# A change to a kernel

A Trainium2 kernel in raw Bass. Each change is traced through the code before it is run; then its result is given, and at the end why.

## The inputs

The reference program's inputs, by name, type and shape:

~~~text
x: float32 [4, 512, 128]
ctx_1024: float32 [4, 32, 128]
L0_xattn_wq: float32 [128, 128]
L0_xattn_bq: float32 [128]
L0_xattn_wk: float32 [128, 128]
L0_xattn_bk: float32 [128]
L0_xattn_wv: float32 [128, 128]
L0_xattn_bv: float32 [128]
L0_xattn_wo: float32 [128, 128]
L0_xattn_bo: float32 [128]
L0_ffn_Wr: float32 [128, 8]
L0_ffn_br: float32 [8]
L0_ffn_W_up: float32 [4, 128, 341]
L0_ffn_b_up: float32 [4, 341]
L0_ffn_W_down: float32 [8, 341, 128]
L0_ffn_b_down: float32 [8, 128]
L1_xattn_Wq: float32 [128, 128]
L1_xattn_Wkv: float32 [256, 128]
L1_xattn_Wout: float32 [128, 128]
L1_ffn_W1: float32 [8, 512, 128]
L1_ffn_b1: float32 [8, 512]
L1_ffn_W2: float32 [8, 128, 512]
L1_ffn_b2: float32 [8, 128]
~~~

## The kernel

This version passes the check below. Parts that the changes do not touch are left out, as marked.

~~~python
from contextlib import ExitStack
import numpy as np
import concourse.bass as bass
from concourse import mybir
B, SEQ, D = 4, 512, 128
KV = 32
P = 128
N_TOK = B * SEQ
TILES = N_TOK // P
TPB = SEQ // P
HEADS = (16, 8)
EXPERTS, GROUPS = 8, 4
CAP = N_TOK // EXPERTS
HALVES = CAP // P
# ... lines 15 to 34 left out
KEEP_ROUTER = 2
# ... lines 36 to 40 left out
ROUTED, SEARCHED = 3, 5
# ... lines 42 to 44 left out
PER = SPARSE // PARTS
# ... lines 46 to 64 left out
W_Q, W_QS, W_K, W_KS, W_V, W_O = range(6)
class Chain:
    def __init__(self, engine, semaphore):
        self.engine, self.semaphore, self.count = engine, semaphore, 0
    def step(self, instruction):
        instruction.then_inc(self.semaphore, 1)
        self.count += 1
    def settle(self):
        self.engine.wait_ge(self.semaphore, self.count)
def build(nc, ins, out):
    with ExitStack() as ctx:
        def sb(name, shape, dt=F32):
            return ctx.enter_context(nc.sbuf_tensor(name, shape, dt))
        def sem(name):
            return ctx.enter_context(nc.semaphore(name))
        bank = [ctx.enter_context(nc.psum_tensor(f"bank{i}", [P, 512], F32)) for i in range(8)]
        TX = bank[0]
        ring = bank[1:4]
        score_bank = bank[4:6]
        ctx_bank, sum_bank = bank[6], bank[7]
        q1_bank = ctx_bank, sum_bank
        last_ctx, last_sum = ring[0], ring[1]
        w21_bank = TX, ring[2], score_bank[0]
        fin_bank = ring[2], ctx_bank, score_bank[0], ring[0]
# ... lines 89 to 102 left out
        def ksum(name):
            return csum[:, CSUM[name][0]:CSUM[name][1]]
        def k16(name):
            return c16[:, C16[name][0]:C16[name][1]]
        w_att = [sb(f"w_att{a}", [P, 6, D]) for a in range(2)]
# ... lines 108 to 124 left out
        x_mid = sb("x_mid", [P, TILES, D])
        x_add = sb("x_add", [P, TILES, D])
        xn = sb("xn", [P, TILES, D])
# ... lines 128 to 130 left out
        rstd = sb("rstd", [P, TILES])
# ... lines 132 to 150 left out
        recip = sb("recip", [P, SEQ])
        recip_few = sb("recip_few", [P, P])
        att_t = [sb(f"att_t{i}", [P, SEQ]) for i in range(2)]
# ... lines 154 to 216 left out
        class Attention:
            def __init__(self, a):
# ... lines 219 to 246 left out
                self.recip_ready = sem(f"recip_ready_{a}")
                self.spread_psum = sem(f"spread_psum_{a}")
                self.spread_ready = sem(f"spread_ready_{a}")
                self.att_ready = sem(f"att_ready_{a}")
                self.out_psum = sem(f"out_psum_{a}")
                self.resid_done = sem(f"resid_done_{a}")
        att = [Attention(0), Attention(1)]
# ... lines 254 to 277 left out
        x3c_ready = sem("x3c_ready")
        fin_psum, fin_copied, fin_pool, fin_ready = (
            sem("fin_psum"), sem("fin_copied"), sem("fin_pool"), sem("fin_ready"))
# ... lines 281 to 286 left out
        def wait_tokens_early(engine, n, b, j=TPB - 1):
# ... lines 288 to 294 left out
        def wait_tokens_late(engine, n, b, j=TPB - 1):
# ... lines 296 to 301 left out
        def _(sp):
            def get(dst, src, name):
                sp.dma_start(dst, src).then_inc(load[name], 16)
# ... lines 305 to 331 left out
            for b in range(B):
                span = slice(TPB * b, TPB * (b + 1))
                wait_tokens_late(sp, 1, b)
                sp.dma_start(tok(dispatch)[:, span, 0:D], xn[:, span, :]).then_inc(dispatched[0], 16)
# ... lines 336 to 342 left out
            def quarter(dst, i, b, landed):
                sp.dma_start(dst, tok(y[i])[:, TPB * b:TPB * (b + 1), :]).then_inc(landed, 16)
# ... lines 345 to 358 left out
            for b in range(B):
                if b < 2:
                    sp.wait_ge(fin_pool, b + 1)
                else:
                    sp.wait_ge(fin_ready, TPB * (b - 1))
                sp.dma_start(out[:, TPB * b:TPB * (b + 1), :], xn[:, TPB * b:TPB * (b + 1), :]).then_inc(stored, 16)
            sp.wait_ge(stored, 16 * B)
        def pe_transpose_context(pe, L):
            pe.wait_ge(load["ctx"], 16)
            pe.wait_ge(load["c32_first"], 16)
            nc.tensor.transpose(score_bank[0][:, 0:P], ctx_rows[:, :], k32("ident")).then_inc(L.ctx_psum, 1)
        def pe_project_keys(pe, L):
            W = w_att[L.a]
            pe.wait_ge(load["w_att0" if L.a == 0 else "att1"], 16 * (1 + L.a))
            pe.wait_ge(att[0].ctx_t_ready, 1)
            keys = ctx_t[:, :, 0, :]
            nc.tensor.matmul(L.k_bank[:, 0:P], W[:, W_K, :], keys, start=True, stop=True)
            nc.tensor.matmul(L.k_bank[:, P:2 * P], W[:, W_KS, :], keys, start=True, stop=True).then_inc(L.k_psum, 1)
        def pe_project_values(pe, L):
            for b in range(B):
                last = nc.tensor.matmul(L.v_bank[:, b * P:(b + 1) * P], ctx_t[:, b, :, :], w_att[L.a][:, W_V, :],
# ... lines 380 to 384 left out
        def dve_rotate_keys(dve, chain, L):
# ... lines 386 to 391 left out
            if L.a == 0:
                chain.step(nc.vector.scalar_tensor_tensor(k_a[:, :, :], kp, b_col[:, 2:3], cos, ALU.add, ALU.mult))
                chain.step(nc.vector.scalar_tensor_tensor(k_b[:, :, :], ks, b_col[:, 3:4], sin, ALU.add, ALU.mult))
            else:
                chain.step(nc.vector.tensor_tensor(k_a[:, :, :], kp, cos, ALU.mult))
                chain.step(nc.vector.tensor_tensor(k_b[:, :, :], ks, sin, ALU.mult))
            chain.settle()
            nc.vector.tensor_tensor(k_rot[:, :, :], k_a[:, :, :], k_b[:, :, :], ALU.add).then_inc(L.k_rot_ready, 1)
# ... lines 400 to 403 left out
        def dve_values(dve, L):
# ... lines 405 to 408 left out
            nc.vector.tensor_tensor(v_bd[:, :, :], vp, mask, ALU.mult).then_inc(L.v_bd_ready, 1)
        def four_heads(engine, L):
            o = k_bd[:, :, :].rearrange("p b (h k) -> p b h k", h=4)
            return engine.tensor_tensor(o, k_rot[:, :, None, :].to_broadcast([P, B, 4, KV]),
                                        k32(f"four{L.a}")[:, None, :, None].to_broadcast([P, B, 4, KV]), ALU.mult)
        def spread_keys(engine, L, b):
            o = k_bdr[:, b, 0:L.heads * KV].rearrange("p (h k) -> p h k", h=L.heads)
            return engine.tensor_tensor(o, k_rot[:, b:b + 1, :].to_broadcast([P, L.heads, KV]),
                                        k32(f"head{L.a}")[:, :, None].to_broadcast([P, L.heads, KV]), ALU.mult)
        def pe_transpose_tokens(pe, n, b, dst):
            for j in range(TPB):
                (wait_tokens_late if n % 2 else wait_tokens_early)(pe, n, b, j)
                last = nc.tensor.transpose(dst[:, j * P:(j + 1) * P], xn[:, TPB * b + j, :], k32("ident"))
            last.then_inc(xn_psum[n], 1)
# ... lines 423 to 436 left out
        def q_product(L, b, i, dst):
            rhs = xn_t[:, TPB * b:TPB * (b + 1), :].rearrange("p j t -> p (j t)")
            return nc.tensor.matmul(dst[:, :], w_att[L.a][:, (W_Q, W_QS)[i], :], rhs, start=True, stop=True)
# ... lines 440 to 442 left out
        def pe_max_scores(pe, L, b, i):
            width = L.heads * KV
            per = 512 // width
            dst = pe_fill(pe, L, use_max(L, b) + i)
            pe.wait_ge(L.qr_ready, b + 1)
            for k in range(per):
                j = i * per + k
                last = nc.tensor.matmul(dst[:, k * width:(k + 1) * width], q_tr[b % 2][:, j * P:(j + 1) * P],
                                        k_bdr[:, b, 0:width], start=True, stop=True)
            last.then_inc(L.ring_filled, 1)
        def pe_transpose_maxima(pe, L, n, b):
# ... lines 454 to 457 left out
            mt = TX[:, :].bitcast(BF16)
# ... lines 459 to 461 left out
        def pe_scores(pe, L, b, g):
# ... lines 463 to 469 left out
            rows_g = slice(g * L.cols, (g + 1) * L.cols)
            nc.tensor.matmul(score_bank[v % 2][:, :], k_bd[rows_g, b, :], q_t[b % 2][rows_g, :],
                             start=True, stop=False)
        def pe_subtract_maxima(pe, L, b, g):
            if g == 0:
                pe.wait_ge(L.m_t_ready, b + 1)
            nc.tensor.matmul(score_bank[(L.hg * b + g) % 2][:, :], ksm(f"neg{L.a}")[:, g * P:(g + 1) * P], m_t[b % 2][:, :],
                             start=False, stop=True).then_inc(L.scores_ready, 1)
        def pe_spread(pe, L, b):
            dst = last_sum if b == B - 1 else sum_bank
            pe.wait_ge(L.recip_ready, b + 1)
            for c in range(4):
# ... lines 482 to 487 stand in the diff
                act.wait_ge(L.att_ready, b)
            nc.scalar.activation(recip[:, :], (last_sum if b == B - 1 else sum_bank)[:, :],
                                 ACT.Copy).then_inc(L.spread_ready, 1)
        def pe_values(pe, L, b):
# ... lines 492 to 499 stand in the diff
                        pe.wait_ge(L.resid_done, b)
                else:
                    dst = last_ctx if last_batch else ctx_bank
                    if 1 <= b < B - 1:
                        pe.wait_ge(L.att_ready, b)
                if summing:
                    pe.wait_ge(load["csum"], 16)
                    for g in range(L.hg):
                        pe.wait_ge(L.probs_ready, L.hg * b + g + 1)
                        for c in range(4):
                            last = nc.tensor.matmul(dst[32 * c:32 * c + 32, 0:P], ksum(f"sum{L.a}")[:, 32 * g:32 * g + 32],
                                                    probs[(L.hg * b + g) % 4][:, c * P:(c + 1) * P],
                                                    start=(g == 0), stop=(g == L.hg - 1), skip_group_check=True)
                    last.then_inc(L.sum_ready, 1)
                    continue
                for g in range(L.hg):
                    pe.wait_ge(L.probs_ready, L.hg * b + g + 1)
                    last = nc.tensor.matmul(dst[g * L.cols:(g + 1) * L.cols, :], v_bd[:, b, g * L.cols:(g + 1) * L.cols],
                                            probs[(L.hg * b + g) % 4][:, :], start=True, stop=True)
                last.then_inc(L.ctx_ready, 1)
        def pe_project_out(pe, L, b):
            pe.wait_ge(L.att_ready, b + 1)
            if b == B - 1:
                pe.wait_ge(L.resid_done, b)
            for j in range(TPB):
                last = nc.tensor.matmul(sum_bank[:, j * P:(j + 1) * P], att_t[b % 2][:, j * P:(j + 1) * P],
                                        w_att[L.a][:, W_O, :], start=True, stop=True)
            last.then_inc(L.out_psum, 1)
        def keep_clock(n, dst):
            for _ in range(n):
                nc.tensor.matmul(dst[:, :], ksm("ones"), ksm("neg0"), start=True, stop=True)
        def pe_attention(pe, L, n, aside, ramp=None, behind_rows=None):
# ... lines 532 to 536 left out
            pe_transpose_tokens(pe, n, 0, TX)
            if behind_rows is not None:
                behind_rows()
            if L.a == 0:
                pe_project_keys(pe, L)
            pe_project_q(pe, L, n, 0)
            if L.a == 0:
                pe_project_values(pe, L)
                pe.wait_ge(load["csm"], 16)
                keep_clock(KEEP_VALUES, ctx_bank)
# ... lines 547 to 555 left out
            pe_transpose_tokens(pe, n, 1, sum_bank)
# ... lines 557 to 559 left out
            for b in range(B):
                pe_transpose_maxima(pe, L, n, b)
                if b == 0:
# ... lines 563 to 570 left out
                    if L.a == 1:
                        keep_clock(KEEP_RAMP, TX)
                    pe_transpose_tokens(pe, n, 2, TX)
# ... lines 574 to 576 left out
                else:
                    if b + 1 < B:
                        keys_ready(b + 1)
                    for pair in range(0, L.hg, 2):
# ... lines 581 to 584 left out
                        if pair == 0:
                            pe_spread(pe, L, b - 1)
# ... lines 587 to 590 left out
                    break
                if b == 1:
                    pe_transpose_tokens(pe, n, 3, TX)
                if b >= 1:
                    pe_project_out(pe, L, b - 1)
                if b + 2 < B:
                    pe_project_q(pe, L, n, b + 2)
                else:
                    pe_transpose_tokens(pe, n + 1, b - 2, TX)
                if b == 0:
# ... lines 601 to 620 stand in the diff
                                 ACT.Copy).then_inc(xn_t_ready[n], 1)
        def act_attention(act, L, n, behind_rows=None):
            def tokens(b):
                act_tokens(act, n, b, sum_bank if b == 1 else TX)
            def rounded_q(b):
                act.wait_ge(L.q_ready, b + 1)
                nc.scalar.activation(q_tr[b % 2][:, :], q_t[b % 2][:, :], ACT.Copy).then_inc(L.qr_ready, 1)
            def copy_back(b):
                act.wait_ge(back_psum, b - 1)
                nc.scalar.activation(x_in[:, TPB * b:TPB * (b + 1), :].rearrange("p j d -> p (j d)"), sum_bank[:, :],
                                     ACT.Copy).then_inc(back_copied, 1)
            def normalise():
                act.wait_ge(root_ready, 1)
                for t in range(TPB, 2 * TPB):
                    nc.scalar.activation(xn[:, t, :], x_in[:, t, :], ACT.Identity, bias=ln_a[:, t:t + 1],
                                         scale=rstd[:, t:t + 1]).then_inc(xn_act, 1)
# ... lines 637 to 648 left out
            for b in range(B):
                rows_m = 2 * L.heads
                act.wait_ge(L.m_psum, b + 1)
                nc.scalar.activation(m_t[b % 2][0:rows_m, :], TX[:, :].bitcast(BF16)[0:rows_m, 0:SEQ],
                                     ACT.Copy).then_inc(L.m_t_ready, 1)
# ... lines 654 to 657 left out
                for g in range(L.hg):
# ... lines 659 to 662 left out
                    nc.scalar.activation(probs[v % 4][:, :], score_bank[v % 2][:, :], ACT.Exp,
                                         scale=L.scale).then_inc(L.probs_ready, 1)
                    if v == 1:
                        rounded_q(1)
                    if g == 1 and b >= 1:
                        act_spread(act, L, b - 1)
                if b == 0:
                    act_rough(act, n, 3)
                if b + 2 < B:
                    tokens(b + 2)
                elif b == B - 2:
# ... lines 674 to 680 stand in the diff
            cos, sin = rope[L.a][:, 0, :], rope[L.a][:, 1, :]
            def query(b):
                if b >= 1:
                    dve.wait_ge(L.q_ready, b)
                u = use_q(L, b)
                for i, (dst, table) in enumerate(((q_a, cos), (q_b, sin))):
                    if b == 1:
                        src, filled, read, count = q1_bank[i], L.q1_psum, L.q1_read, i + 1
                    else:
                        src, filled, read, count = ring[(u + i) % 3], L.ring_filled, L.ring_read, u + i + 1
                    dve.wait_ge(filled, count)
                    if L.a == 0:
                        nc.vector.scalar_tensor_tensor(dst[:, :], src[:, :], b_col[:, i:i + 1], table,
                                                       ALU.add, ALU.mult).then_inc(read, 1)
                    else:
                        nc.vector.tensor_tensor(dst[:, :], src[:, :], table, ALU.mult).then_inc(read, 1)
                dve.wait_ge(read, count)
                nc.vector.tensor_tensor(q_t[b % 2][:, :], q_a[:, :], q_b[:, :], ALU.add).then_inc(L.q_ready, 1)
            def maximum(b):
                per = TPB // L.hg
                for i in range(L.hg):
                    if i == L.hg // 2 and b >= 2:
                        scale(b - 2)
# ... lines 704 to 707 left out
                                            X_AXIS, ALU.max).then_inc(L.ring_read, 1)
                dve.wait_ge(L.ring_read, use_max(L, b) + L.hg)
                hi, lo = m_hl[b % 2][:, :, 0:L.heads], m_hl[b % 2][:, :, L.heads:2 * L.heads]
                chain.step(nc.vector.tensor_copy(hi, m_max[:, :, 0:L.heads]))
                chain.settle()
                nc.vector.tensor_tensor(lo, m_max[:, :, 0:L.heads], hi, ALU.subtract).then_inc(L.m_ready, 1)
            def invert(b):
                dve.wait_ge(L.sum_ready, b + 1)
                nc.vector.reciprocal(recip_few[:, :], (last_sum if b == B - 1 else sum_bank)[:, 0:P]).then_inc(L.recip_ready, 1)
            def scale(b):
# ... lines 718 to 732 stand in the diff
            query(0)
            early(1)
            maximum(0)
            early(2)
            query(1)
            early(3)
# ... lines 739 to 763 stand in the diff
            chain.settle()
            for t in range(TPB * b, TPB * (b + 1)):
                last = nc.vector.bn_aggr(moments[:, t, :], stats[:, t, :])
            last.then_inc(moments_ready[n], 1)
        def rough_count(n, b):
            return B * n + b + 1
        def act_rough(act, n, b):
            span = slice(TPB * b, TPB * (b + 1))
            act.wait_ge(moments_ready[n], b + 1)
            nc.scalar.activation(ln_s[:, span], moments[:, span, 1], ACT.Ln, bias=eps[:, 0:1]).then_inc(log_ready, 1)
            act.wait_ge(log_ready, rough_count(n, b))
            nc.scalar.activation(rstd[:, span], ln_s[:, span], ACT.Exp, scale=-0.5).then_inc(rough_ready, 1)
        def dve_refine(dve, chain, n, b, batches=1):
            span = slice(TPB * b, TPB * (b + batches))
            r, a, v = rstd[:, span], ln_a[:, span], ln_v[:, span]
            dve.wait_ge(moments_ready[n], b + batches)
            chain.step(nc.vector.tensor_scalar(v, moments[:, span, 1], EPS, None, ALU.add))
            dve.wait_ge(rough_ready, rough_count(n, b + batches - 1))
            chain.step(nc.vector.scalar_tensor_tensor(a, r, -0.5, r, ALU.mult, ALU.mult))
            chain.settle()
            chain.step(nc.vector.tensor_tensor(a, a, v, ALU.mult))
            chain.settle()
            chain.step(nc.vector.scalar_tensor_tensor(r, a, 1.5, r, ALU.add, ALU.mult))
            chain.settle()
        def dve_normalise(x, n, t):
            nc.vector.tensor_scalar(xn[:, t, :], x[:, t, :], moments[:, t, 0:1], rstd[:, t:t + 1],
                                    ALU.subtract, ALU.mult).then_inc(xn_dve[n], 1)
        def pool_refine(pool, chain, n, b):
            ops = nc.gpsimd
            span = slice(TPB * b, TPB * (b + 1))
            r, a, v = rstd[:, span], ln_a[:, span], ln_v[:, span]
            pool.wait_ge(moments_ready[n], b + 1)
            chain.step(ops.tensor_scalar(v, moments[:, span, 1], EPS, -0.5, ALU.add, ALU.mult))
            pool.wait_ge(rough_ready, rough_count(n, b))
            chain.step(ops.tensor_tensor(a, r, r, ALU.mult))
            chain.settle()
            chain.step(ops.tensor_tensor(a, a, v, ALU.mult))
            chain.settle()
            chain.step(ops.tensor_scalar(a, a, 1.5, None, ALU.add))
            chain.settle()
            chain.step(ops.tensor_tensor(r, r, a, ALU.mult))
            chain.settle()
        def pool_centre(x, span):
            return nc.gpsimd.tensor_tensor(xn[:, span, :], x[:, span, :],
                                           moments[:, span, 0:1].to_broadcast([P, TPB, D]), ALU.subtract)
        def pool_normalise(pool, chain, x, n, b):
# ... lines 810 to 812 left out
            span = slice(TPB * b, TPB * (b + 1))
            chain.step(pool_centre(x, span))
            chain.settle()
            nc.gpsimd.tensor_tensor(xn[:, span, :], xn[:, span, :], rstd[:, span][:, :, None].to_broadcast([P, TPB, D]),
                                    ALU.mult).then_inc(xn_pool[n], 1)
        @block.gpsimd
        def _(pool):
# ... lines 820 to 825 left out
            for i in range(2):
                chain.settle()
                chain.step(P_.memset(hidden[i][BIAS_ROW:P, FT - 1, :], 1.0))
            chain.settle()
# ... lines 830 to 838 left out
            pool.wait_ge(att[0].k_rot_ready, 1)
            four_heads(P_, att[0]).then_inc(att[0].k_bd_pool, 1)
            for b in range(1, B):
                if b > 1:
                    pool_normalise(pool, chain, x_in, 0, b)
                spread_keys(P_, att[0], b).then_inc(att[0].k_bd_pool, 1)
            pool.wait_ge(load["b_row"], 16)
            for b in range(B):
                P_.tensor_tensor(x_add[:, TPB * b:TPB * (b + 1), :], x_in[:, TPB * b:TPB * (b + 1), :],
                                 b_row[:, None, :].to_broadcast([P, TPB, D]), ALU.add).then_inc(bo_added, 1)
            for b in range(B - 1):
                pool_normalise(pool, chain, x_mid, 1, b)
            pool.wait_ge(att[0].scores_ready, B * att[0].hg)
            pool.wait_ge(xn_dve[1], TPB)
            keys(att[1])
# ... lines 854 to 864 left out
            def add(e):
# ... lines 866 to 872 left out
                for h in range(HALVES):
                    c = h * EXPERTS + e
                    P_.indirect_dma_start(
# ... lines 876 to 878 left out
                        compute_op=ALU.bypass if first else ALU.add).then_inc(added[Y_OF[e]], 16)
            pool.wait_ge(att[1].k_bd_pool, 1 + B)
            for e in range(SPARSE):
                gather(e)
            for e in range(SPARSE):
                add(e)
            last = slice(TPB * (B - 1), TILES)
            pool.wait_ge(dense_added, 2 * TILES)
            pool.wait_ge(y_whole, 16)
            chain.step(P_.tensor_tensor(x_in[:, last, :], x_in[:, last, :], y_back[0][:, last, :], ALU.add))
            pool.wait_ge(x2_ready, 2)
            pool.wait_ge(y_half[1], 32)
            chain.settle()
# ... lines 892 to 894 left out
            P_.tensor_tensor(x_in[:, last, :], x_in[:, last, :], y_last(B - 1), ALU.add).then_inc(x_last, 1)
            for b in range(2, B):
                pool_normalise(pool, chain, x_in, 2, b)
            def add_bias(b, x):
                P_.tensor_tensor(x_add[:, TPB * b:TPB * (b + 1), :].rearrange("p (g t) d -> p g t d", t=TPG),
                                 x[:, TPB * b:TPB * (b + 1), :].rearrange("p (g t) d -> p g t d", t=TPG),
                                 c21[:, 2 * b:2 * b + 2, :][:, :, None, :].to_broadcast([P, 2, TPG, D]),
                                 ALU.add).then_inc(x3c_ready, 1)
            def final(b):
                span = slice(TPB * b, TPB * (b + 1))
                pool.wait_ge(fin_copied, b + 1)
                pool.wait_ge(x3c_ready, b + 2)
                P_.tensor_tensor(xn[:, span, :], xn[:, span, :], x_add[:, span, :], ALU.add).then_inc(fin_pool, 1)
# ... lines 908 to 918 left out
            pool_centre(x_mid, slice(TPB * (B - 2), TPB * (B - 1))).then_inc(xn_pool[3], 1)
            add_bias(B - 2, x_mid)
            final(0)
            pool.wait_ge(fin_ready, 1)
            final(1)
        @block.scalar
        def _(act):
            def get(dst, src, name):
                act.dma_start(dst, src).then_inc(load[name], 16)
# ... lines 928 to 938 left out
            act.wait_ge(att[0].ctx_psum, 1)
            nc.scalar.activation(
                ctx_t[:, :, :, :],
                score_bank[0][:, 0:P].rearrange("p (b k) -> p b k", b=B)[:, :, None, :].to_broadcast([P, B, 4, KV]),
                ACT.Copy).then_inc(att[0].ctx_t_ready, 1)
            act_tokens(act, 0, 0, TX)
            act_rough(act, 0, 1)
            nc.scalar.activation(ident_bf[:, :], k32("ident"), ACT.Copy).then_inc(ident_ready, 1)
            act_attention(act, att[0], 0)
            def combined(g):
                act.wait_ge(w21_psum, g + 1)
                nc.scalar.activation(w21[:, g, :], w21_bank[g][:, 0:D], ACT.Copy).then_inc(w21_ready, 1)
# ... lines 951 to 959 left out
            act.wait_ge(att[0].out_psum, B)
            for u in range(DENSE_UPS):
# ... lines 962 to 966 left out
                if u == OT + SEARCHED - ROUTED + 1:
                    act.wait_ge(w21_psum, SEARCHED)
                    nc.scalar.activation(w21[:, ROUTED:SEARCHED, :].rearrange("p g d -> p (g d)"),
                                         score_bank[0][:, D:(SEARCHED - ROUTED + 1) * D], ACT.Copy).then_inc(w21_ready, 1)
                if f == FT - 1:
                    nc.scalar.activation(mid(b, f)[BIAS_ROW:P, :].rearrange("p (j t) -> p j t", j=TPB),
                                         k32("ones")[BIAS_ROW:P, None, :].to_broadcast([P - BIAS_ROW, TPB, P]),
                                         ACT.Copy).then_inc(mid_ones, 1)
            def copy_rows(e):
# ... lines 976 to 978 left out
                nc.scalar.activation(rows_t[e % 2][:, :], bank[e % 2][:, 0:CAP], ACT.Copy).then_inc(rows_t_ready, 1)
# ... lines 980 to 993 left out
            for g in range(GEMMS):
                half = g // 4
                nc.scalar.activation(c_one[half][:, g % 4, :], bank[4][:, half * D:(half + 1) * D], ACT.Copy,
                                     scale=k32("crow")[:, g:g + 1]).then_inc(c_one_ready, 1)
            for half in range(2):
                act.wait_ge(cb_psum, half + 1)
                nc.scalar.activation(c21[:, 4 * half:4 * half + 4, :].rearrange("p g d -> p (g d)"),
                                     (ring[2], score_bank[0])[half][:, :], ACT.Copy).then_inc(c21_copied, 1)
            act_rough(act, 2, 0)
            def last_combined():
                act.wait_ge(w21_psum, GEMMS)
                nc.scalar.activation(w21[:, SEARCHED:GEMMS, :].rearrange("p g d -> p (g d)"),
                                     score_bank[1][:, 0:(GEMMS - SEARCHED) * D], ACT.Copy).then_inc(w21_ready, 1)
            act_attention(act, att[1], 2, last_combined)
            for b in range(2):
                act.wait_ge(fin_psum, b + 1)
                nc.scalar.activation(xn[:, TPB * b:TPB * (b + 1), :].rearrange("p j d -> p (j d)"), fin_bank[b][:, :],
                                     ACT.Copy).then_inc(fin_copied, 1)
# ... lines 1012 to 1016 left out
        def _(dve):
            chain = Chain(dve, dve_step)
            V = nc.vector
# ... lines 1020 to 1057 left out
            V.tensor_tensor(weight[:, :, :], l_exp[:, :, :], l_sum[:, :, None].to_broadcast([P, TILES, EXPERTS]),
                            ALU.mult).then_inc(weight_ready, 1)
# ... lines 1060 to 1062 left out
            for s in range(STEPS):
# ... lines 1064 to 1069 left out
                if s > 0:
                    chain.step(V.tensor_tensor(tried_k, base.bitcast(bits_type).rearrange("p e o -> p o e")
                                               .to_broadcast([P, 8, EXPERTS]), step_bits(s), ALU.bitwise_or))
                chain.settle()
                cf = tried_k[:, 1:8, :].bitcast(value_type)
                for part in counted_parts(s):
                    n = part.stop - part.start
                    V.tensor_tensor(above[:, :, part, :],
# ... lines 1078 to 1083 left out
                cnt = bank[2][:, 0:CANDS * EXPERTS].rearrange("p (k e) -> p k e", k=CANDS)
                chain.step(V.scalar_tensor_tensor(found[s % 2].rearrange("p e k -> p k e")[:, 1:8, :], cnt, float(CAP), cf,
                                                  ALU.is_ge, ALU.mult))
                chain.settle()
                chain.step(V.tensor_reduce(after[(s + 1) % 2][:, :, 0:1], found[s % 2][:, :, :], X_AXIS, ALU.max))
                chain.settle()
            limit = hit_w[STEPS % 2][:, :, 0:1].rearrange("p e o -> p o e").to_broadcast([P, TILES, EXPERTS])
            V.tensor_tensor(picks[:, 0, 0:TILES, :], weight[:, :, :], limit, ALU.is_gt).then_inc(picks_ready, 1)
            V.tensor_tensor(picks[:, 1, 0:TILES, :], weight[:, :, :], limit, ALU.is_equal).then_inc(picks_ready, 1)
            dve.wait_ge(picks_ready, 2)
            chain.step(V.tensor_scalar(pos_far[:, :, :, :], picks[:, :, 0:TILES, :], -4096.0, 4096.0 - BELOW, ALU.mult, ALU.add))
            chain.settle()
            dve.wait_ge(prefix_ready, 1)
            pre = bank[5][:, 0:2 * (TILES + 1) * EXPERTS].rearrange("p (k t e) -> p k t e", k=2, t=TILES + 1)
            chain.step(V.tensor_tensor(pos_k[:, :, :, :], pre[:, :, 0:TILES, :], pos_far[:, :, :, :], ALU.add))
            chain.settle()
            chain.step(V.tensor_tensor(pos_k[:, 1, :, :], pos_k[:, 1, :, :],
                                       pre[:, 0, TILES:TILES + 1, :].to_broadcast([P, TILES, EXPERTS]), ALU.add))
            chain.settle()
            chain.step(V.tensor_tensor(pos_a[:, :, :], pos_k[:, 0, :, :], pos_k[:, 1, :, :], ALU.min))
            chain.settle()
            chain.step(V.tensor_scalar(pos_h[:, 0, :, :], pos_a[:, :, :], ROUND, ROUND, ALU.add, ALU.subtract))
            chain.settle()
            chain.step(V.tensor_tensor(pos_h[:, 1, :, :], pos_a[:, :, :], pos_h[:, 0, :, :], ALU.subtract))
            chain.settle()
# ... lines 1109 to 1112 left out
            def onehot(dst, i, part):
                return V.tensor_tensor(dst[part],
                                       pos_h[:, i, :, PER * part:PER * (part + 1)][:, :, None, :]
                                       .to_broadcast([P, TILES, SLOT_B, PER]), digits[i], ALU.is_equal)
            def numbers(part):
                V.tensor_tensor(onehot_b[part], onehot_b[part], token, ALU.mult).then_inc(onehot_ready, 1)
            def own(part):
                dve.wait_ge(ids_place_psum, 2 * part + 1)
                V.tensor_tensor(ids[:, part, :], bank[6 - part][0:PART_ROWS, 0:PART_ROWS], k32("expert")[0:PART_ROWS, :],
                                ALU.mult).then_inc(ids_slots_ready, 1)
            def slots(part):
                dve.wait_ge(ids_place_psum, 2 * part + 2)
                V.tensor_copy(slot_token[:, :].rearrange("p (h e) -> p h e", h=HALVES)[:, :, PER * part:PER * (part + 1)],
                              bank[7 - 5 * part][:, 0:HALVES * PER].rearrange("p (h e) -> p h e", h=HALVES)
                              ).then_inc(ids_slots_ready, 1)
            chain.step(onehot(onehot_b, 1, 0))
            chain.settle()
# ... lines 1130 to 1133 left out
            chain.settle()
# ... lines 1135 to 1137 left out
            chain.step(V.scalar_tensor_tensor(dense_gate[:, :, :], pos_a[:, :, SPARSE:], float(CAP) - BELOW - 0.5,
                                              weight[:, :, SPARSE:], ALU.is_lt, ALU.mult))
            own(1)
            slots(1)
            def dense_sum(i, b, base):
                dve.wait_ge(dense_psum, B * i + b + 1)
                for j in range(TPB):
                    t = TPB * b + j
                    V.scalar_tensor_tensor(x_in[:, t, :], dense_bank[i][b][:, j * D:(j + 1) * D], dense_gate[:, t, i:i + 1],
                                           base[:, t, :], ALU.mult, ALU.add).then_inc(dense_added, 1)
            def scale_rows(e):
                dve.wait_ge(down_psum, e + 1)
                for h in range(HALVES):
                    V.tensor_scalar(expert_out[:, e, h, :], bank[6 + e % 2][:, h * D:(h + 1) * D],
                                    rows[:, e * HALVES + h, D + e:D + e + 1], None, ALU.mult).then_inc(expert_ready, 1)
            chain.settle()
            for b in range(B):
                dense_sum(0, b, x_mid)
# ... lines 1156 to 1163 left out
            chain.step(V.tensor_tensor(x_in[:, 0:2 * TPB, :], x_in[:, 0:2 * TPB, :], y_back[0][:, 0:2 * TPB, :], ALU.add))
            chain.settle()
            dve.wait_ge(y_half[0], 32)
            span = slice(0, TILES // 2)
            chain.step(V.tensor_tensor(x_in[:, span, :], x_in[:, span, :], y_back[1][:, span, :], ALU.add))
            chain.settle()
            def sum_up(b):
                span = slice(TPB * b, TPB * (b + 1))
                dve.wait_ge(y_loaded[b], 16)
                V.tensor_tensor(x_in[:, span, :], x_in[:, span, :], y_last(b), ALU.add).then_inc(x2_ready, 1)
# ... lines 1174 to 1180 left out
            def early2(step):
                if step == 1:
                    dve_refine(dve, chain, 2, 1)
                    span = slice(TPB, 2 * TPB)
                    V.scalar_tensor_tensor(ln_a[:, span], moments[:, span, 0], -1.0, rstd[:, span], ALU.mult,
                                           ALU.mult).then_inc(root_ready, 1)
                elif step >= 2:
                    b = step
                    if b == 2:
                        dve.wait_ge(back_copied, 1)
                    else:
                        dve.wait_ge(x_last, 1)
                    dve_moments(chain, 2, x_in, b)
            dve_attention(dve, chain, att[1], 2, x_in, early2)
            dve.wait_ge(moments_ready[3], B)
            for t in range(TILES - TPB, TILES):
# ... lines 1197 to 1219 stand in the diff
                for _ in range(n):
                    nc.tensor.matmul(TX[:, 0:P], zero[:, :], zero[:, :], start=True, stop=True)
            pe.wait_ge(zeroed, 1)
            raise_clock(WARM0[0])
            pe_transpose_context(pe, att[0])
            raise_clock(WARM0[1])
            def combined_product(g, k):
                if g < ROUTED:
                    dst = w21_bank[g][:, 0:D]
                elif g < SEARCHED:
                    dst = score_bank[0][:, (g - ROUTED + 1) * D:(g - ROUTED + 2) * D]
                    if g == ROUTED and k == 0:
                        pe.wait_ge(w21_ready, ROUTED)
                else:
                    dst = score_bank[1][:, (g - SEARCHED) * D:(g - SEARCHED + 1) * D]
                product = nc.tensor.matmul(dst, w1[:, g, k, :], w2t[:, g, k, :], start=(k == 0), stop=(k == OT - 1),
# ... lines 1236 to 1253 left out
            def dense_down(i, t):
# ... lines 1255 to 1258 left out
                if i == 0 and t == 0:
                    pe.wait_ge(att[1].v_bd_ready, 1)
# ... lines 1261 to 1268 left out
            def route(b):
                pe.wait_ge(xn_t_ready[1], b + 1)
                for t in range(TPB * b, TPB * (b + 1)):
                    last = nc.tensor.matmul(bank[5][:, t * EXPERTS:(t + 1) * EXPERTS], xn_t[:, t, :], wr[:, 0:EXPERTS],
                                            start=False, stop=True, skip_group_check=True)
                return last
            def route_first():
                pe.wait_ge(load["router"], 32)
                nc.tensor.matmul(bank[5][:, 0:TILES * EXPERTS], k32("ones"), br[:, :], start=True, stop=True,
                                 skip_group_check=True)
                route(0)
            pe_attention(pe, att[0], 0, route_first)
            route(1)
# ... lines 1282 to 1288 stand in the diff
            last.then_inc(router_psum, 1)
            pe_project_values(pe, att[1])
            dense_up(0)
            combined(2)
            def bias_rows(half):
                for k in range(OT):
                    for q in range(4):
                        g = 4 * half + q
                        last = nc.tensor.matmul(bank[4][32 * q:32 * q + 32, half * D:(half + 1) * D], b1c[:, k, :],
                                                w2t[:, g, k, :], start=(k == 0), stop=(k == OT - 1),
                                                skip_group_check=True)
                last.then_inc(c_psum, 1)
            def bias_everywhere(half):
                pe.wait_ge(c_one_ready, 4 * (half + 1))
                nc.tensor.matmul((ring[2], score_bank[0])[half][:, :], k32("ones"),
                                 c_one[half].rearrange("p g d -> p (g d)"),
                                 start=True, stop=True).then_inc(cb_psum, 1)
            for s in range(STEPS):
                for t in range(TILES):
                    for i, part in enumerate(counted_parts(s)):
                        if t == part.start:
                            pe.wait_ge(above_ready, 2 * s + 1 + i)
                    last = nc.tensor.matmul(bank[2][:, 0:CANDS * EXPERTS], ksm("ones"), above[:, :, t, :],
# ... lines 1312 to 1316 left out
                elif s < OT + 2:
# ... lines 1318 to 1322 left out
            pre = bank[5][:, 0:2 * (TILES + 1) * EXPERTS].rearrange("p (k t e) -> p k t e", k=2, t=TILES + 1)
# ... lines 1324 to 1333 left out
            def slots_of(part):
# ... lines 1335 to 1337 left out
                for t in range(TILES):
                    last = nc.tensor.matmul(bank[6 - part][0:PART_ROWS, 0:PART_ROWS], onehot_b[part][:, t, :, :],
                                            onehot_a[part][:, t, :, :], start=(t == 0), stop=(t == TILES - 1))
                last.then_inc(ids_place_psum, 1)
            def place(part):
                pe.wait_ge(ids_slots_ready, 2 * part + 1)
                by_a = ids[:, part, :].rearrange("p (h l e) -> p l h e", h=HALVES, l=8)
                dst = bank[7 - 5 * part][:, 0:HALVES * PER].rearrange("p (h e) -> p h e", h=HALVES)
                for l in range(8):
                    last = nc.tensor.matmul(dst, k16("place")[0:PART_ROWS, l * P:(l + 1) * P], by_a[:, l, :, :],
# ... lines 1348 to 1357 left out
            def transpose_rows(e):
# ... lines 1359 to 1361 left out
                for h in range(HALVES):
                    last = nc.tensor.transpose(bank[e % 2][:, h * P:(h + 1) * P], rows[:, e * HALVES + h, 0:D],
                                               k32("ident"))
                last.then_inc(rows_psum, 1)
            def up(e):
# ... lines 1367 to 1371 left out
                pair = bank[2 + 2 * (e % 2)], bank[3 + 2 * (e % 2)]
# ... lines 1373 to 1376 left out
            def down(e):
# ... lines 1378 to 1380 left out
                for h in range(HALVES):
                    for f in range(FT):
                        last = nc.tensor.matmul(bank[6 + e % 2][:, h * D:(h + 1) * D], hidden[e % 2][:, f, h * P:(h + 1) * P],
# ... lines 1384 to 1406 left out
            for half in range(2):
                bias_rows(half)
            def back_sum(rows, first=False, last=False):
                product = nc.tensor.matmul(sum_bank[:, :], k32("ident"), rows.rearrange("p j d -> p (j d)"),
# ... lines 1411 to 1413 left out
            third = slice(2 * TPB, 3 * TPB)
# ... lines 1415 to 1420 left out
            for half in range(2):
                bias_everywhere(half)
# ... lines 1423 to 1425 left out
                pe.wait_ge(y_half[1], 32)
                back_sum(y_back[1][:, third, :])
            def ramp():
                pe.wait_ge(y_loaded[2], 16)
                back_sum(y_last(2), last=True)
                pe.wait_ge(c21_copied, 2)
                pe.wait_ge(w21_ready, ROUTED + 2)
            def combined_ffn(b):
                pe.wait_ge(xn_t_ready[3], b + 1)
                if b == 1:
# ... lines 1436 to 1451 stand in the diff
    hd = D // heads
    dim = hd // 2
    e = np.arange(D) % hd
    if interleaved:
        freq = np.exp(-np.arange(dim, dtype=f4) * f4(np.log(f4(10000.0))) / f4(dim)).astype(f4)
        which, sign = e // 2, np.where(e % 2, 1.0, -1.0)
    else:
        freq = (f4(1.0) / np.power(f4(10000.0), np.arange(0, hd, 2, dtype=f4) / f4(hd))).astype(f4)
        which, sign = e % dim, np.where(e < dim, -1.0, 1.0)
    ang = (np.arange(SEQ, dtype=f4)[None, :] * freq[which][:, None]).astype(f4)
# ... lines 1462 to 1466 left out
def _constants():
# ... lines 1468 to 1471 left out
    def put(dst, table, name, value):
        dst[:, table[name][0]:table[name][1]] = value
# ... lines 1474 to 1483 left out
    for a in range(2):
# ... lines 1485 to 1488 left out
        put(csum, CSUM, f"spread{a}", (p[:, None] // 32 == c[None, :]) & (p[:, None] % 32 == e[None, :] // hd[a]))
# ... lines 1490 to 1554 left out
~~~

## The check

Each version is built for the chip and then run in the instruction-level simulator with its race detector on. The run must end, and the outputs must be finite and agree with the reference within bounds. A version can fail by a data race, a semaphore race, a deadlock, NaN or inf, wrong values, a read of memory that it has not written, or a refusal by the build. The simulator fills memory that was never written with NaN and refuses most reads of bytes that still belong to an earlier tile.

## Change 1, to the kernel above

~~~diff
--- before.py
+++ after.py
@@ -482,6 +482,27 @@
                 last = nc.tensor.matmul(dst[:, c * P:(c + 1) * P], ksum(f"spread{L.a}")[:, c * P:(c + 1) * P],
                                         recip_few[:, :], start=True, stop=True)
             last.then_inc(L.spread_psum, 1)
+        def pe_spread_halves(pe, L):
+            pe.wait_ge(L.recip_ready, B)
+            for half, dst in enumerate((last_sum, TX)):
+                for i in range(2):
+                    c = 2 * half + i
+                    last = nc.tensor.matmul(dst[:, i * P:(i + 1) * P], ksum(f"spread{L.a}")[:, c * P:(c + 1) * P],
+                                            recip_few[:, :], start=True, stop=True)
+                last.then_inc(L.spread_psum, 1)
+        def act_spread_halves(act, L):
+            act.wait_ge(L.att_ready, B - 1)
+            for half, src in enumerate((last_sum, TX)):
+                act.wait_ge(L.spread_psum, B + half)
+                nc.scalar.activation(recip[:, 2 * P * half:2 * P * (half + 1)], src[:, 0:2 * P],
+                                     ACT.Copy).then_inc(L.spread_ready, 1)
+        def pe_project_last(pe, L):
+            for j in range(TPB):
+                if j % 2 == 0:
+                    pe.wait_ge(L.att_ready, B + j // 2)
+                last = nc.tensor.matmul(last_sum[:, j * P:(j + 1) * P], att_t[(B - 1) % 2][:, j * P:(j + 1) * P],
+                                        w_att[L.a][:, W_O, :], start=True, stop=True)
+            last.then_inc(L.out_psum, 1)
         def act_spread(act, L, b):
             act.wait_ge(L.spread_psum, b + 1)
             if b >= 1:
@@ -492,8 +513,7 @@
             last_batch = b == B - 1
             if last_batch:
                 pe.wait_ge(L.ring_read, ring_uses(L))
-            sums_first = last_batch and L.a == 0
-            for summing in (sums_first, not sums_first):
+            for summing in (last_batch and L.a == 1, not (last_batch and L.a == 1)):
                 if summing:
                     dst = last_sum if last_batch else sum_bank
                     if 1 <= b < B - 1:
@@ -601,20 +621,20 @@
                     pe.wait_ge(L.q_ready, 2)
                 pe_values(pe, L, b)
             if L.a == 0:
+                pe_values(pe, L, B - 1)
+                pe_project_keys(pe, att[1])
                 pe_project_out(pe, L, B - 2)
-                pe_values(pe, L, B - 1)
                 pe_spread(pe, L, B - 1)
                 pe_transpose_tokens(pe, n + 1, 1, TX)
-                pe_project_keys(pe, att[1])
+                aside()
                 pe_project_out(pe, L, B - 1)
-                aside()
                 return
             pe_values(pe, L, B - 1)
+            pe_spread_halves(pe, L)
             pe_project_out(pe, L, B - 2)
-            pe_spread(pe, L, B - 1)
+            pe_project_last(pe, L)
             pe_transpose_tokens(pe, n + 1, 1, TX)
             aside()
-            pe_project_out(pe, L, B - 1)
         def act_tokens(act, n, b, src):
             act.wait_ge(xn_psum[n], b + 1)
             nc.scalar.activation(xn_t[:, TPB * b:TPB * (b + 1), :].rearrange("p j t -> p (j t)"), src[:, :],
@@ -674,7 +694,10 @@
                     act_tokens(act, n + 1, 0, TX)
                 if 1 <= b < B - 1:
                     act_rough(act, n + 1, b - 1)
-            act_spread(act, L, B - 1)
+            if L.a == 0:
+                act_spread(act, L, B - 1)
+            else:
+                act_spread_halves(act, L)
             act_tokens(act, n + 1, 1, TX)
             act_rough(act, n + 1, B - 2)
         def dve_attention(dve, chain, L, n, resid, early):
@@ -718,15 +741,21 @@
                 dve.wait_ge(L.spread_ready, b + 1)
                 nc.vector.tensor_tensor(att_t[b % 2][:, :], (last_ctx if b == B - 1 else ctx_bank)[:, :], recip[:, :],
                                         ALU.mult).then_inc(L.att_ready, 1)
+            def scale_last():
+                for half in range(2):
+                    span = slice(2 * P * half, 2 * P * (half + 1))
+                    dve.wait_ge(L.spread_ready, B + half)
+                    nc.vector.tensor_tensor(att_t[(B - 1) % 2][:, span], last_ctx[:, span], recip[:, span],
+                                            ALU.mult).then_inc(L.att_ready, 1)
             def residual(b):
+                src = last_sum if L.a == 1 and b == B - 1 else sum_bank
                 dve.wait_ge(L.out_psum, b + 1)
                 if L.a == 0:
                     dve.wait_ge(bo_added, b + 1)
                 span = slice(TPB * b, TPB * (b + 1))
-                nc.vector.tensor_tensor(x_mid[:, span, :].rearrange("p j d -> p (j d)"), sum_bank[:, :],
+                nc.vector.tensor_tensor(x_mid[:, span, :].rearrange("p j d -> p (j d)"), src[:, :],
                                         resid[:, span, :].rearrange("p j d -> p (j d)"),
                                         ALU.add).then_inc(L.resid_done, 1)
-            def residual_moments(b):
                 dve.wait_ge(L.resid_done, b + 1)
                 dve_moments(chain, n + 1, x_mid, b)
             early(0)
@@ -739,25 +768,25 @@
             for b in range(B):
                 if b + 1 < B:
                     maximum(b + 1)
-                else:
+                elif L.a == 0:
                     scale(b - 1)
                 if 1 <= b < B - 1:
                     residual(b - 1)
-                    residual_moments(b - 1)
                 if b + 2 < B:
                     query(b + 2)
-                if b == B - 1 and L.a == 0:
-                    residual(B - 2)
+                if b == B - 1:
+                    dve.wait_ge(L.spread_psum, B - 1)
                 invert(b)
-            if L.a == 1:
-                residual(B - 2)
-            residual_moments(B - 2)
-            scale(B - 1)
             if L.a == 0:
                 dve.wait_ge(L.k_bd_pool, B)
                 dve_rotate_keys(dve, chain, att[1])
+                residual(B - 2)
+                scale(B - 1)
+            else:
+                scale(B - 2)
+                scale_last()
+                residual(B - 2)
             residual(B - 1)
-            residual_moments(B - 1)
         def dve_moments(chain, n, x, b):
             for t in range(TPB * b, TPB * (b + 1)):
                 chain.step(nc.vector.bn_stats(stats[:, t, :], x[:, t, :]))
@@ -1197,23 +1226,19 @@
                 V.tensor_scalar(xn[:, t, :], x_mid[:, t, :], moments[:, t, 0:1], None,
                                 ALU.subtract).then_inc(xn_dve[3], 1)
             dve_refine(dve, chain, 3, B - 2, 2)
-            for b in (B - 2, B - 1):
-                if b == B - 1:
-                    dve.wait_ge(x3c_ready, 1)
-                    span = slice(TPB * b, TPB * (b + 1))
-                    chain.step(V.tensor_tensor(x_add[:, span, :].rearrange("p j d -> p (j d)"), sum_bank[:, :],
-                                               x_add[:, span, :].rearrange("p j d -> p (j d)"), ALU.add))
-                    chain.settle()
-                else:
-                    dve.wait_ge(x3c_ready, b + 2)
-                dve.wait_ge(fin_psum, b + 1)
-                for j in range(TPB):
-                    t = TPB * b + j
-                    if b == B - 1 and j == TPB // 2:
-                        dve.wait_ge(fin_psum, B + 1)
-                    src = last_sum if b == B - 1 and j >= TPB // 2 else fin_bank[b]
-                    V.scalar_tensor_tensor(xn[:, t, :], src[:, j * D:(j + 1) * D], rstd[:, t:t + 1],
-                                           x_add[:, t, :], ALU.mult, ALU.add).then_inc(fin_ready, 1)
+            dve.wait_ge(x3c_ready, 1)
+            span = slice(TPB * (B - 1), TILES)
+            chain.step(V.tensor_tensor(x_add[:, span, :].rearrange("p j d -> p (j d)"), last_sum[:, :],
+                                       x_add[:, span, :].rearrange("p j d -> p (j d)"), ALU.add))
+            chain.settle()
+            dve.wait_ge(x3c_ready, B)
+            for i, t in enumerate(range(TPB * (B - 2), TILES)):
+                j = t % TPB
+                if j % 2 == 0:
+                    dve.wait_ge(fin_psum, B - 1 + i // 2)
+                src = (TX, sum_bank)[i // TPB] if j >= TPB // 2 else fin_bank[B - 2 + i // TPB]
+                V.scalar_tensor_tensor(xn[:, t, :], src[:, j * D:(j + 1) * D], rstd[:, t:t + 1],
+                                       x_add[:, t, :], ALU.mult, ALU.add).then_inc(fin_ready, 1)
         @block.tensor
         def _(pe):
             def raise_clock(n):
@@ -1282,7 +1307,7 @@
             combined(0)
             pe_transpose_tokens(pe, 1, B - 2, ring[1])
             combined(1)
-            keep_clock(KEEP_ROUTER, ctx_bank)
+            keep_clock(KEEP_ROUTER, bank[4])
             pe_transpose_tokens(pe, 1, B - 1, ring[0])
             for b in range(B - 2, B):
                 last = route(b)
@@ -1436,16 +1461,16 @@
                     pe.wait_ge(att[1].att_ready, B - 1)
                 for j in range(TPB):
                     t = TPB * b + j
-                    dst = last_sum if b == B - 1 and j >= TPB // 2 else fin_bank[b]
+                    dst = (TX, sum_bank)[b - B + 2] if b >= B - 2 and j >= TPB // 2 else fin_bank[b]
                     last = nc.tensor.matmul(dst[:, j * D:(j + 1) * D], xn_t[:, t, :], w21[:, t // TPG, :],
                                             start=True, stop=True)
-                    if j == TPB - 1 or (b == B - 1 and j == TPB // 2 - 1):
+                    if j == TPB - 1 or (b >= B - 2 and j == TPB // 2 - 1):
                         last.then_inc(fin_psum, 1)
             pe_attention(pe, att[1], 2, lambda: combined_ffn(0), ramp, second_sum)
             combined_ffn(1)
             pe_transpose_tokens(pe, 3, B - 2, TX)
+            pe_transpose_tokens(pe, 3, B - 1, score_bank[1])
             combined_ffn(B - 2)
-            pe_transpose_tokens(pe, 3, B - 1, score_bank[1])
             combined_ffn(B - 1)
 def _rope_table(heads, interleaved):
     f4 = np.float32
~~~

### Trace

1. Hunks in order.
 - New `pe_spread_halves`, `act_spread_halves` and `pe_project_last`: `last_sum` (bank 2), `TX` (bank 0), `recip`, `recip_few`, `spread_psum`, `spread_ready`, `att_ready`, `out_psum`.
 - `pe_values`: the sum-first order moves from layer 0 to layer 1 in batch 3.
 - PE tail: layer 0 is values(3), keys of `att[1]`, out(2), spread(3), tokens, aside, out(3). Layer 1 is values(3), halves, out(2), `pe_project_last`, tokens, aside.
 - ACT tail: halves for layer 1.
 - DVE: `scale_last`; `residual` takes in the moments and reads `last_sum` for the last batch of layer 1; the tail is reordered; a wait on `spread_psum` precedes `invert(3)`.
 - Final DVE block: one loop over tiles 8..15.
 - `keep_clock(KEEP_ROUTER, bank[4])`.
 - `combined_ffn`: second halves go to `TX` and `sum_bank`, with more `fin_psum`. The transpose of batch 3 moves ahead of `combined_ffn(2)`.

2. `pe_spread_halves` writes `last_sum[:, 0:256]`. Is the sum in columns 0:128 still being read? `pe.wait_ge(L.recip_ready, B)` needs the fourth `invert`, the only reader. It also writes `TX[:, 0:256]`. The last earlier use of TX is the transposed maxima of batch 3, copied by ACT into `m_t`. PE itself waited `m_t_ready` 4 in `pe_subtract_maxima` before values(3). The tokens (3,0) copy from TX precedes that copy on ACT. TX is free.

3. `recip_few`: `invert(3)` overwrites what spread(2) reads. Formerly layer 0 had residual(2) (`out_psum` 3) in front, and layer 1 had `scale(2)`. Now `dve.wait_ge(L.spread_psum, B - 1)` demands 3, and spreads 0, 1, 2 give 3. That replaces both removed orders.

4. Counts in layer 1. `spread_psum`: 3 after batch 2, then 4 and 5. ACT waits `B + half` = 4, 5. `spread_ready`: 3, then 4, 5; `scale_last` waits 4, 5. `att_ready`: 3 after `scale(2)`, then 4, 5; `pe_project_last` waits 4 at j=0 and 5 at j=2. Half 0 of `att_t` is columns 0:256, tiles j=0,1. The later printed `att[1].att_ready` wait is `B - 1` = 3, unaffected by the extra count.

5. Does ACT overwrite `recip` before `scale(2)` has read it? `act.wait_ge(L.att_ready, B - 1)` is 3, set by `scale(2)`. Could this cycle? `scale(2)` sits after `invert(3)`, which needs `sum_ready` 4 from values(3). That needs all layer 1 `probs_ready`. ACT's `act_spread(2)` right after those exps needs `att_ready` 2, from `scale(1)` inside `maximum(3)`, and `spread_psum` 3, issued before values(3). PE values(3) uses banks 1 and 2 and does not wait for `att_ready` 3. No cycle.

6. `scale` starts at `dve.wait_ge(L.spread_ready, b + 1)` and never waits for the context. With sums first, is the context complete for `scale_last`? The spread matmuls are issued after both products, and the Trainium skill (TensorE) states that MATMULs complete in program order. The spread semaphore therefore covers bank 1 as well.

7. `pe_project_last` writes all of bank 2. Its wait on `att_ready` 4 implies that ACT has read half 0 there. Half 1 lives in TX, so ACT's second read and the PE writes use different banks. DVE meanwhile reads bank 1. Under the PSUM page of the Trainium skill, collisions are per bank and quadrant, so these pairs do not meet. The tokens (3,1) transpose then writes TX after `att_ready` 5, which implies the second ACT copy.

8. Layer 1 residuals: out(2) writes bank 7 after `att_ready` 3, hence after ACT's read of spread(2). residual(2) waits `out_psum` 3 and residual(3) waits 4, reading `last_sum`. Dropping the `resid_done` wait is harmless there, because batch 3 no longer writes bank 7. `att_t[1]` is overwritten by `scale_last` after residual(1) has waited `out_psum` 2.

9. Layer 0 tail. PE: keys of `att[1]` need `load["att1"]` 32; the code issuing that load is left out. They then write `L.k_bank`, also left out. Could that be ctx_bank, still read by `scale(2)`? In the passing version `keep_clock` wrote ctx_bank with nothing printed ordering it after the key rotation, which argues against ctx_bank. The same reasoning speaks against 5 (route), 7 (out(3)), 0, 1, 2 and 3. Bank 4 remains plausible; its exps are over, since values(3) waited every `probs_ready`. This stays an inference.

10. DVE there: scale(2), invert(3), rotate, residual(2), scale(3), residual(3). Rotate waits for keys on PE, issued before out(2) with no need of residual(2). Spread(3) needs `recip_ready` 4, set before rotate. The aside runs before out(3): `route(0)` needs `xn_t_ready[1]` 1, copied in ACT's loop. Tokens (1,1) need residual(1), done at b=2. out(3) waits `att_ready` 4 and `resid_done` 3; neither needs out(3). The chain is acyclic.

11. `keep_clock(..., bank[4])`: if bank 4 holds the keys, is rotation finished? PE passed out(3), whose `pe.wait_ge(L.resid_done, b)` is 3. residual(2) follows rotate, whose two PSUM readers were settled by `chain.settle()`. `combined(2)` comes later on PE. Nothing else printed reads bank 4 at that point.

12. Final product. `fin_psum`: batches 0 and 1 give 1, 2; batch 2 gives 3, 4; batch 3 gives 5, 6. DVE waits `B - 1 + i // 2` at i=0,2,4,6: 3, 4, 5, 6. Sources: i=0,1 bank 4; i=2,3 TX; i=4,5 bank 1; i=6,7 bank 7. PE chooses `(TX, sum_bank)[b - B + 2]`, index 0 and 1, with the same columns `j * D`. They match.

13. Are those banks free? TX held tokens (3,2), and `combined_ffn(2)` waits `xn_t_ready[3]` 3 after that copy. Bank 1 was last read by `scale_last`, covered by `att_ready` 5 on PE. Bank 7 was read by residual(2), which precedes the moments of batch 3 and hence `xn_t_ready[3]` 4. Bank 2 is no longer a destination, so the add from `last_sum[:, :]` sees the projection.

14. Transposing batch 3 earlier reads `xn` written by DVE under `xn_dve[3]`, before any final wait on DVE. Bank 5 is distinct from TX. ACT's copies at 1012-1016 are left out; both transposes precede both products. DVE overwrites `xn` tiles 8..15 only after `fin_psum` 3, issued after both transposes.

15. `x3c_ready`: 1 for the batch 3 seed, then `B` = 4, as before. Pool raises the fourth before `pool.wait_ge(fin_ready, 1)`, so no circle forms. `fin_ready` reaches 8; SP waits 4 and 8 for the last two stores. `chain.settle()` precedes the reads of `x_add`. Each DVE operation has one PSUM input.

16. Weighing: counts, banks and waits agree wherever printed. The riskiest new access is the early key projection of `att[1]`, with its bank unseen; the all-probabilities wait in values(3) closes it for bank 4. The riskiest fully printed one is the spread into TX, closed by `pe.wait_ge(L.m_t_ready, b + 1)`. The forecast is a pass, with remaining doubt on the unseen lines.

Verdict before the run: it passes the check (chance of passing: 85 in 100).

### Result

The version passed the check.

## Why change 1 passed

A near version failed with a data race:

~~~text
PsumBankConflict: PSUM bank conflict (core 0): DVE READ(bank4) and the earlier PE WRITE(bank4) both use PSUM bank 4, partitions 0-31, and nothing orders them: the earlier instruction is PE instruction #918 and engine DVE is only synchronized with PE instructions through #916.
Prior Instruction I-2736 :  PE Matmult out=[dt.float32@bank4_set+384:[[512, 128], [1, 128]]] in=[dt.float32@w21_set+640:[[1024, 128], [1, 128]], dt.float32@xn_t_set+1408:[[2048, 128], [1, 128]]] start_tensor_calc=True stop_tensor_calc=True tile_size=(128, 128) tile_position=(0, 0)  update:S[fin_psum]++1
[cut]
~~~

From that version to this one:

~~~diff
--- before.py
+++ after.py
@@ -1237,5 +1237,5 @@
                 if j % 2 == 0:
                     dve.wait_ge(fin_psum, B - 1 + i // 2)
-                src = fin_bank[B - 2] if i < TPB else sum_bank if j >= TPB // 2 else fin_bank[B - 1]
+                src = (TX, sum_bank)[i // TPB] if j >= TPB // 2 else fin_bank[B - 2 + i // TPB]
                 V.scalar_tensor_tensor(xn[:, t, :], src[:, j * D:(j + 1) * D], rstd[:, t:t + 1],
                                        x_add[:, t, :], ALU.mult, ALU.add).then_inc(fin_ready, 1)
@@ -1462,5 +1462,5 @@
                 for j in range(TPB):
                     t = TPB * b + j
-                    dst = sum_bank if b == B - 1 and j >= TPB // 2 else fin_bank[b]
+                    dst = (TX, sum_bank)[b - B + 2] if b >= B - 2 and j >= TPB // 2 else fin_bank[b]
                     last = nc.tensor.matmul(dst[:, j * D:(j + 1) * D], xn_t[:, t, :], w21[:, t // TPG, :],
                                             start=True, stop=True)
~~~

The easiest place to break was the final product of batch 2. PE now raises `fin_psum` at j=1 and j=3, and DVE starts at `dve.wait_ge(fin_psum, B - 1 + i // 2)`, which is 3 for i=0. At 3 only tiles 8 and 9 are covered; PE may still be writing tiles 10 and 11. Those go to TX (bank 0) through `dst = (TX, sum_bank)[b - B + 2]`, while DVE reads tiles 8 and 9 in `fin_bank[2]`, bank 4. Value 4 covers TX. Batch 3 splits the same way over banks 1 and 7, under values 5 and 6.

The near version kept all four products of batch 2 in `fin_bank[b]` with the same half-way waits. Its message names the PE write at `bank4_set+384`, with `xn_t_set+1408` (1408/128 = tile 11) and `w21_set+640` (group 5): j=3. That is PE #918, while DVE is synchronized only through #916, which the code makes j=1. Disjoint columns do not help. The rule is the PSUM page's: two engines may not access one bank and quadrant at once. The message applies it by bank for partitions 0-31. The old kernel waited for `fin_psum` 3, then raised only at j=3 of batch 2, before any bank 4 read.

On a chip. No chip run of this version is shown, and a pass in the simulator leaves that open.

The trace in hindsight. The forecast was right. Step 12 decided most of it: waits 3, 4, 5, 6 against sources bank 4, TX, bank 1, bank 7, which recount correctly. It matched source to destination but never asked what PE may still write once `fin_psum` is 3; step 13 asked only whether older contents were gone. Step 7 did ask that question for the spread halves.

Step 9 rested on left-out lines and a guess for the key bank, and step 11 built on it; the pass shows no simulator fault there but does not name the bank. Steps 13 and 14 leaned on the left-out ACT copies, and step 15 on left-out Pool lines for the fourth `x3c_ready`.

To carry over. When a semaphore raised once per PSUM bank is split so that a reader may start half-way, check that the producer's remaining writes go to another bank; disjoint columns of the same bank and quadrant still collide.
